# A change to a kernel

A Trainium2 kernel in raw Bass. Each change is traced through the code before it is run; then its result is given, and at the end why.

## The inputs

From the reference program:

~~~python
kernel_name = 'mk_conv_preact_d4_conv_nchw384_r4_a704d7'
~~~

The reference program's inputs, by name, type and shape:

~~~text
x: float32 [16, 96, 16, 16]
L0_conv_qkv_w: float32 [288, 96]
L0_conv_qkv_b: float32 [288]
L0_conv_proj_w: float32 [96, 96]
L0_conv_proj_b: float32 [96]
L0_conv_rpb_table: float32 [225, 12]
L0_conv_rel_index: int32 [64, 64]
L1_conv_w_qkv: float32 [96, 1152]
L1_conv_w_out: float32 [384, 96]
L1_conv_b_out: float32 [96]
L1_conv_pos_emb: float32 [15, 15]
L2_conv_w_dw: float32 [96, 1, 3, 3]
L2_conv_w_pw: float32 [96, 96, 1, 1]
L3_conv_q_w: float32 [96, 96]
L3_conv_q_gamma: float32 [96]
L3_conv_q_beta: float32 [96]
L3_conv_q_mean: float32 [96]
L3_conv_q_var: float32 [96]
L3_conv_k_w: float32 [96, 96]
L3_conv_k_gamma: float32 [96]
L3_conv_k_beta: float32 [96]
L3_conv_k_mean: float32 [96]
L3_conv_k_var: float32 [96]
L3_conv_v_w: float32 [96, 96]
L3_conv_v_gamma: float32 [96]
L3_conv_v_beta: float32 [96]
L3_conv_v_mean: float32 [96]
L3_conv_v_var: float32 [96]
L3_conv_p_w: float32 [96, 96]
L3_conv_p_gamma: float32 [96]
L3_conv_p_beta: float32 [96]
L3_conv_p_mean: float32 [96]
L3_conv_p_var: float32 [96]
~~~

## The kernel

This version passes the check below. Parts that the changes do not touch are left out, as marked.

~~~python
from contextlib import ExitStack
import numpy as np
import concourse.bass as bass
from concourse import mybir
F32 = mybir.dt.float32
BF16 = mybir.dt.bfloat16
I32 = mybir.dt.int32
ALU = mybir.AluOpType
ACT = mybir.ActivationFunctionType
AX = mybir.AxisListType
B, C, SIDE = 16, 96, 16
T = SIDE * SIDE
WIN, WT, NW = 8, 64, 4
HEADS, NP, NU, NH = 12, 3, 2, 2
# ... lines 15 to 24 left out
PAIR_COLS = 2 * WT
CONSTS = {}
_at = 0
for _name, _n in (("ident", 128), ("qmask0", NP), ("kmask0", NH), ("kmask1", NH), ("group_mean", C), ("ones", 128),
                  ("head_blocks", C), ("masks", 2 * WT), ("rows", 2), ("minus_half", 1), ("perm", NW * WT)):
# ... lines 30 to 32 left out
def constants():
    c = np.zeros((128, N_CONST), np.float32)
    p = np.arange(128)
    def put(name, value, rows=128):
        a, b = CONSTS[name]
        c[:rows, a:b] = value
    put("ident", np.eye(128))
    put("qmask0", (p[:, None] % 64 // (NH * HD0) == np.arange(NP)) * np.float32(HD0 ** -0.5))
# ... lines 41 to 43 left out
    put("group_mean", (ch[:, None] // GROUP == ch[None] // GROUP) / np.float32(GROUP * T), C)
# ... lines 45 to 51 left out
        m[w % 2, :, w // 2] = (ud & (w % 2 == 1)) | (lr & (w // 2 == 1))
    put("masks", m.reshape(128, 2 * WT) * np.float32(NEG))
    perm = np.zeros((WT, NW, WT))
    for w in range(NW):
        src = tok // WIN * WIN + (tok % WIN + w // 2 * 4) % WIN
        perm[WT - 1 - src, w, tok] = 1
    put("perm", perm.reshape(WT, NW * WT), WT)
    put("minus_half", -0.5)
    put("rows", np.stack([p, p + REL_LO], 1))
    return c
class Attention:
    def __init__(self, n, hd):
        self.n, self.hd = n, hd
# ... lines 65 to 74 stand in the diff
        return [i for i, use in enumerate(self.plan) if use[0] == "v"][j if self.wide else 0]
    def rank(self, i):
        return sum((use[0] == "v") == (self.plan[i][0] == "v") for use in self.plan[:i])
class AttentionSems:
    def __init__(self, sem, n):
        self.xn_ready = sem(f"l{n}_xn_ready")
        self.qk_ready = sem(f"l{n}_qk_ready")
        self.v_ready = sem(f"l{n}_v_ready")
        self.evac_a = sem(f"l{n}_evac_a")
        self.evac_b = sem(f"l{n}_evac_b")
        self.scores_ready = sem(f"l{n}_scores_ready")
        self.scores_free = sem(f"l{n}_scores_free")
        self.biased = sem(f"l{n}_biased")
# ... lines 88 to 91 left out
        self.probsT_sb = sem(f"l{n}_probsT_sb")
        self.pv_done = sem(f"l{n}_pv_done")
        self.divided = sem(f"l{n}_divided")
        self.turned = sem(f"l{n}_turned")
        self.heads_sb = sem(f"l{n}_heads_sb")
        self.out_ready = sem(f"l{n}_out_ready")
        self.y_ready = sem(f"l{n}_y_ready")
        self.residual = sem(f"l{n}_residual")
def build(nc, a, out):
    ctx = ExitStack()
    with ctx:
        ctx.enter_context(nc.allow_non_contiguous_dma(reason="small weights and tables, loaded once"))
        def sb(name, shape, dt=F32):
            return ctx.enter_context(nc.sbuf_tensor(name, shape, dt))
        def sem(name):
            return ctx.enter_context(nc.semaphore(name))
# ... lines 108 to 115 stand in the diff
        x = sb("x", [C, B * T])
        cst = sb("cst", [128, N_CONST])
        def const(name, rows=128):
            lo, hi = CONSTS[name]
            return cst[0:rows, lo:hi]
        ident = const("ident")
        ones = const("ones")
        w0_raw = sb("w0_raw", [C, 3, C])
        w0T = sb("w0T", [128, 2 * 128 + C])
        b0_qk = sb("b0_qk", [128, 2])
        b0_q = sb("b0_q", [128, NP])
        b0_k = sb("b0_k", [128, NH])
# ... lines 128 to 139 left out
        p1 = sb("p1", [128, NP, C])
# ... lines 141 to 173 left out
        xn = [sb(f"xn{i}", [128, T]) for i in range(2)]
        q0 = [sb(f"q0_{i}", [128, NP, T]) for i in range(2)]
        k0 = [sb(f"k0_{i}", [128, NW, NH, WT]) for i in range(2)]
        v0 = [sb(f"v0_{i}", [128, NW, NP * NU, NH * (HD0 + 1)]) for i in range(2)]
        q1 = [sb(f"q1_{i}", [128, NP, T]) for i in range(2)]
        k1 = [sb(f"k1_{i}", [128, NP, NW, NH, WT]) for i in range(2)]
        v1 = [sb(f"v1_{i}", [128, NW, NP * NU, NH * (HD1 + 1)]) for i in range(2)]
        probs = [sb(f"probs{i}", [128, NU, NP * NH, WT]) for i in range(2)]
        row_max = [sb(f"row_max{i}", [128, NU, NP * NH]) for i in range(2)]
        probsT = [sb(f"probsT{i}", [128, NP * 128]) for i in range(4)]
        inv_sum = [sb(f"inv_sum{i}", [128, 2 * HEADS]) for i in range(2)]
        headsN = [sb(f"headsN{i}", [128, INNER]) for i in range(2)]
        heads0 = [sb(f"heads0_{i}", [128, T]) for i in range(2)]
        heads1 = [sb(f"heads1_{i}", [128, NP, T]) for i in range(2)]
        act_first_exp = sb("act_first_exp", [128, 1])
        y_attn = sb("y_attn", [C, T])
        pad = [sb(f"pad{i}", [C, SIDE + 2, 2, SIDE + 2]) for i in range(2)]
        conv = [sb(f"conv{i}", [C, 2 * SIDE, SIDE]) for i in range(2)]
        xn3 = sb("xn3", [C, 2 * T])
        spike_in = sb("spike_in", [128, 2 * T], BF16)
        relu3 = [sb(f"relu3_{i}", [C, 3, 2 * T]) for i in range(2)]
        qkv3 = [sb(f"qkv3_{i}", [C, 3, 2 * T], BF16) for i in range(2)]
        relu_a = sb("relu_a", [C, 2 * T])
        rounded_a = sb("rounded_a", [C, 2 * T])
        rounded = sb("rounded", [C, 2 * T])
# ... lines 199 to 202 left out
        spike_a = sb("spike_a", [128, 2 * T], BF16)
        y3 = sb("y3", [C, 2 * T])
        y_out = [sb(f"y_out{i}", [C, 2 * T]) for i in range(2)]
# ... lines 206 to 217 left out
        gn_step = sem("gn_step")
# ... lines 219 to 221 left out
        L0, L1 = Attention(0, HD0), Attention(1, HD1)
        L0.s, L1.s = AttentionSems(sem, 0), AttentionSems(sem, 1)
        N_X = 4
        def wait(eng, s, v):
            if not (isinstance(v, int) and v <= 0):
                return eng.wait_ge(s, v)
        def x_of(s, n=1):
            return x[:, bass.ds(s * T, n * T)]
# ... lines 230 to 233 left out
        def x_in_of(L, s):
            return (x_turned if L.wide else x)[:, bass.ds(s * T, T)]
# ... lines 236 to 239 left out
        def shifted_pieces(image_like, turned):
            half = WIN // 2
            rolled = turned.rearrange("c (b y x) -> c b y x", b=2, x=WIN)
            pieces = []
            for rows, rows_rolled in ((slice(half, SIDE), slice(0, SIDE - half)), (slice(0, half), slice(SIDE - half, SIDE))):
                lines = image_like.rearrange("c (y x) -> c y x", x=SIDE)[:, rows]
# ... lines 246 to 251 left out
        def _(sp):
# ... lines 253 to 255 left out
            for i in range(N_X):
                sp.dma_start(x[:, i * n * T:(i + 1) * n * T].rearrange("c (b t) -> c b t", t=T),
# ... lines 258 to 267 left out
        def first_loads():
            yield w0_raw[:, :, :], a["L0_conv_qkv_w"].rearrange("(t o) i -> o t i", o=C)
            bias_qk = a["L0_conv_qkv_b"].rearrange("(t p u e) -> u p e t", t=3, p=NP, u=NU)[:, :, :, 0:2]
            for u in range(NU):
                for p in range(NP + 1):
                    at_ = u * 64 + p * NH * HD0
                    yield b0_qk[at_:at_ + NH * HD0, :], bias_qk[u, p % NP]
# ... lines 275 to 277 left out
        def late_loads():
            yield w1[0:C, :], a["L1_conv_w_qkv"]
            yield p1[:, :, :], a["L1_conv_w_out"].rearrange("(p r) c -> r p c", p=NP)
# ... lines 281 to 299 left out
        zero_buffers = [w0T[:, :], p0T[C:, :], *(t[C:, :] for t in xn), *(t[C:, :] for t in heads0),
# ... lines 301 to 317 left out
        def dve_prepare(dve):
# ... lines 319 to 331 left out
            lo = CONSTS["rows"][0]
# ... lines 333 to 340 left out
            step(nc.vector.tensor_tensor(bias1[:, :, :], ps_mix[:, 0:2 * WT].rearrange("p (j k) -> p j k", j=2),
# ... lines 342 to 344 left out
            for u in range(NU):
                step(nc.vector.tensor_copy(
                    w0T[0:C, 0:256].rearrange("c (t u r) -> c u t r", t=2, u=NU)[:, u, :, 0:48].rearrange("c t (p e) -> c t p e", p=NP),
                    bank[0][0:C, 0:2 * C].rearrange("c (t p u e) -> c u t p e", t=2, p=NP, u=NU)[:, u]))
            step(nc.vector.tensor_copy(w0T[0:C, 256:], bank[0][0:C, 2 * C:3 * C]))
            dve.wait_ge(pe_prep, PE_P0)
            step(nc.vector.tensor_copy(p0T[0:C, :], bank[1][0:C, 0:C]))
# ... lines 352 to 355 left out
            def bias_banks(first, end):
                for i in range(first, end):
# ... lines 358 to 360 left out
                    src = bank[2 + i][0:WT, 0:n * 3 * HEADS].rearrange("q (k part g) -> q g k part", k=n, part=3)
# ... lines 362 to 382 left out
            w3 = bank[1][0:C, C:5 * C]
# ... lines 384 to 389 left out
            step(nc.vector.tensor_scalar(q_mean[:, 2:3], bank[0][0:C, 0:1], 1.0 / (C * C), 1e-5, ALU.mult, ALU.max))
# ... lines 391 to 401 left out
            step(nc.vector.tensor_copy(pwT[:, :], bank[0][0:C, C:2 * C]))
# ... lines 403 to 406 left out
        def pe_prepare(pe):
            pe.wait_ge(table_in, TABLE_IN)
            pe.wait_ge(pos_in, 16 * WIN)
            for w in range(NW):
                for yb in range(2):
                    for xb in range(2):
# ... lines 413 to 415 left out
                        last = nc.tensor.matmul(block44(ps_mix[c * WT:(c + 1) * WT, j * WT:(j + 1) * WT], yb, xb),
                                                const("perm", WT)[:, w * WT:(w + 1) * WT],
                                                block44(pos[:, :], yb, xb ^ (w // 2)), start=True, stop=True)
            last.then_inc(pe_prep, 1)
            pe.wait_ge(w_in, W_IN)
            for t in range(3):
                last = nc.tensor.transpose(bank[0][0:C, t * C:(t + 1) * C], w0_raw[:, t, :], ident[0:C, 0:C])
            last.then_inc(pe_prep, 1)
            nc.tensor.transpose(bank[1][0:C, 0:C], p0_raw[:, :], ident[0:C, 0:C]).then_inc(pe_prep, 1)
            pe.wait_ge(dve_prep, done["onehot"])
            for i, k0_ in enumerate(range(0, WT, BIAS_KEYS)):
# ... lines 427 to 429 left out
                for k in range(k0_, min(k0_ + BIAS_KEYS, WT)):
                    for t, n in ((0, REL_LO), (1, REL - REL_LO)):
                        sel = onehot[0:n, t, :].rearrange("r (q k) -> r q k", k=WT)[:, :, k]
                        last = nc.tensor.matmul(bank[2 + i][0:WT, (k - k0_) * 3 * HEADS:(k - k0_ + 1) * 3 * HEADS],
                                                sel, table_parts[0:n, t, :, :], start=(t == 0), stop=(t == 1))
                last.then_inc(pe_prep, 1)
            pe.wait_ge(dve_prep, done["pw_u"])
            nc.tensor.transpose(bank[0][0:C, C:2 * C], pw_u[:, :], ident[0:C, 0:C]).then_inc(pe_prep, 1)
        def pe_late_weights(pe):
            pe.wait_ge(dve_prep, done["pw_abs"])
            for j in range(4):
                last = nc.tensor.transpose(bank[1][0:C, (1 + j) * C:(2 + j) * C], w3_raw[:, j, :], ident[0:C, 0:C])
            last.then_inc(pe_prep, 1)
            nc.tensor.matmul(bank[0][0:C, 0:1], ones[0:C, 0:C], pw_abs[:, :], start=True, stop=True).then_inc(pe_prep, 1)
        STEPS = 8
        SPAN = T // 2
        HB = B // 2
        def gn_count(layer, half):
            return layer * 2 + half + 1
        def dve_stats(dve, layer, s, n=1):
            for j in range(n):
                nc.vector.bn_stats(stats[:, bass.ds((s + j) * 6, 6)], (x_turned if layer == 1 else x)[:, bass.ds((s + j) * T, T)]).then_inc(stat, 1)
        def dve_group_norm(dve, layer, half):
            n = [(gn_count(layer, half) - 1) * STEPS]
            def step(ins):
                n[0] += 1
                ins.then_inc(gn_step, 1)
                dve.wait_ge(gn_step, n[0])
            dve.wait_ge(stat, layer * B + (half + 1) * HB)
# ... lines 459 to 467 left out
            dve.wait_ge(gn_pe, gn_count(layer, half))
            step(nc.vector.tensor_scalar(gn_mean[:, of], ps_mix[0:C, 0:HB], float(SPAN), None, ALU.mult))
            step(nc.vector.tensor_scalar(gn_negmean[:, of], gn_mean[:, of], -1.0, None, ALU.mult))
            step(nc.vector.tensor_tensor(gn_m2[:, :], gn_mean[:, of], gn_mean[:, of], ALU.mult))
            step(nc.vector.tensor_tensor(gn_var[:, :], ps_mix[0:C, HB:2 * HB], gn_m2[:, :], ALU.subtract))
        def pool_group_norm(pool, layer, half):
            n = gn_count(layer, half)
            of = slice(half * HB, (half + 1) * HB)
            pool.wait_ge(gn_step, n * STEPS)
# ... lines 477 to 482 left out
        def gn_ready(eng, layer, half):
            eng.wait_ge(gn_done, 2 * gn_count(layer, half))
        def pe_group_norm(pe, layer, half):
            pe.wait_ge(gn_step, (gn_count(layer, half) - 1) * STEPS + 4)
            nc.tensor.matmul(ps_mix[0:C, 0:2 * HB], const("group_mean", C), gn_in[:, :], start=True, stop=True).then_inc(gn_pe, 1)
        def bank_of(L, parity, i):
            b = (i + parity * len(L.plan)) % 2
            before = sum(L.plan[j][2] for j in range(i) if (j + parity * len(L.plan)) % 2 == b)
            return b, before
        def evacs(L, parity):
            tot = [0, 0]
            for i, use in enumerate(L.plan):
                tot[(i + parity * len(L.plan)) % 2] += use[2]
            return tot
        def evac_before(L, s, parity, b):
            both = evacs(L, 0)[b] + evacs(L, 1)[b]
            if isinstance(s, int):
                return s // 2 * both + (evacs(L, 0)[b] if s % 2 else 0)
            return s.pair * both + (evacs(L, 0)[b] if parity else 0)
        class Sample:
            def __init__(self, pair, parity):
                self.pair, self.parity = pair, parity
            def __add__(self, n):
                return self.pair * 2 + (self.parity + n)
            __radd__ = __add__
            def __mul__(self, n):
                return self.pair * (2 * n) + self.parity * n
            __rmul__ = __mul__
            def shift(self, n):
                return Sample(self.pair + (self.parity + n) // 2, (self.parity + n) % 2)
        def moved(s, n):
            return s + n if isinstance(s, int) else s.shift(n)
        def parity(s):
            return s % 2 if isinstance(s, int) else s.parity
        def win_count(s, w):
            return s * NW + (w + 1)
# ... lines 519 to 522 left out
        def evacuated(eng, L, s, i):
            par = parity(s)
            b, before = bank_of(L, par, i)
            eng.wait_ge(evac_sem(L, par, i), evac_before(L, s, par, b) + before + L.plan[i][2])
        def pe_qkv(pe, L, s, i0, i1):
            par = parity(s)
            if i0 == 0:
                pe.wait_ge(L.s.xn_ready, s + 1)
            for i in range(i0, i1):
                kind, j, _ = L.plan[i]
                b, before = bank_of(L, par, i)
                wait(pe, evac_sem(L, par, i), evac_before(L, s, par, b) + before)
                o = ps_qkv[b]
                if kind != "v":
                    w = w1 if L.wide else w0T
                    for half in {"q": (0,), "k": (1,), "qk": (0, 1)}[kind]:
                        col = half * (INNER if L.wide else 128) + j * 128
                        last = nc.tensor.matmul(o[:, half * T:(half + 1) * T], w[:, col:col + 128], xn[par][:, :],
                                                start=True, stop=True)
                    last.then_inc(L.s.qk_ready, 1)
                    continue
                n = NP * NU * L.hd
                w_v = (w1[:, 2 * INNER:3 * INNER] if L.wide else w0T[:, 256:]).rearrange("i (g h d) -> i h g d", h=NH, d=L.hd)
                windows = range(2 * j, 2 * j + 2) if L.wide else range(NW)
                for at_, w in enumerate(windows):
                    for h in range(NH):
                        last = nc.tensor.matmul(o[h * WT:(h + 1) * WT, at_ * n:(at_ + 1) * n], xn[par][:, w * WT:(w + 1) * WT],
                                                w_v[:, h], start=True, stop=True)
                last.then_inc(L.s.v_ready, 1)
        def pe_scores(pe, L, s, j):
# ... lines 553 to 555 left out
            free = wait(pe, L.s.biased, pair_count(s, j - 1))
            if free is not None:
                free.then_inc(L.s.scores_free, 1)
            par = parity(s)
            for p in range(NP):
                for c in range(2):
                    w = 2 * j + c
                    for u in range(NU):
                        rows = slice(u * 64, (u + 1) * 64)
                        q = (q1 if L.wide else q0)[par][rows, p, w * WT:(w + 1) * WT]
                        k = k1[par][rows, p, w, :, :] if L.wide else k0[par][rows, w, :, :]
                        one = nc.tensor.matmul(ps_scores[c * WT:(c + 1) * WT, u, p * 128:(p + 1) * 128], q, k,
                                               start=True, stop=True)
                        if p == NP - 1 and c == 1:
# ... lines 570 to 578 stand in the diff
            par, n = parity(s), NH * (L.hd + 1)
            if L.wide:
                evacuated(pe, L, s, L.v_index(j))
                wait(pe, L.s.divided, pair_count(s, j - 1))
            elif j == 0:
                evacuated(pe, L, s, L.v_index(0))
                wait(pe, L.s.divided, s * 1)
            for g in range(NP * NU):
                p, u = g // NU, g % NU
                for c in range(2):
                    at_ = (0 if L.wide else j * NP * NU * n) + g * n
                    v = (v1 if L.wide else v0)[par][:, 2 * j + c, g, :]
                    last = nc.tensor.matmul(ps_heads[c * WT:(c + 1) * WT, at_:at_ + n],
                                            probsT[2 * j + u][:, p * 128 + c * WT:p * 128 + (c + 1) * WT], v,
                                            start=True, stop=True)
            last.then_inc(L.s.pv_done, 1)
        def head_count(L, s, j):
            return pair_count(s, j) if L.wide else s + 1
        def heads_before(L, s, j, n):
# ... lines 598 to 616 stand in the diff
                    last = nc.tensor.matmul(o, p1[:, p, :], heads1[parity(s)][:, p, :], start=(p == 0), stop=(p == NP - 1))
            else:
                last = nc.tensor.matmul(o, p0T[:, :], image_of_windows(heads0[parity(s)][:, :]), start=True, stop=True)
            last.then_inc(L.s.out_ready, 1)
        def act_norm(act, L, s):
            act.wait_ge(gn_done, 2 * gn_count(L.n, 0))
            if isinstance(s, int) and s < 2 and L.n:
                act.wait_ge(L0.s.v_ready, (B - 1 + s) * L0.v_uses)
            wait(act, L.s.v_ready, s * L.v_uses - L.v_uses)
            src = x_in_of(L, s) if L.wide else windows_of_image(x_in_of(L, s))
            dst = xn[parity(s)][0:C, :]
            nc.scalar.activation(dst if L.wide else dst.rearrange("c (b y x) -> c b y x", b=2, x=WIN), src, ACT.Identity,
                                 bias=gn_shift[:, bass.ds(s * 1, 1)],
                                 scale=gn_rstd[:, bass.ds(s * 1, 1)]).then_inc(L.s.xn_ready, 1)
# ... lines 631 to 644 stand in the diff
            wait(act, L.s.residual, s * 4)
            nc.scalar.activation(y_attn[:, :], ps_mix[0:C, 0:T], ACT.Identity,
                                 bias=(p1_b if L.wide else p0_b)[:, 0:1]).then_inc(L.s.y_ready, 1)
        def evac_q(eng, L, s, i, j, slot):
            par = parity(s)
            b, _ = bank_of(L, par, i)
            if L.wide:
                src, dst = ps_qkv[b][:, 0:T], q1[par][:, j, :]
                if eng == "act":
                    return nc.scalar.activation(dst, src, ACT.Copy, scale=HD1 ** -0.5)
                return nc.vector.tensor_scalar(dst, src, HD1 ** -0.5, None, ALU.mult)
            src, dst = ps_qkv[b][:, 0:T], q0[par][:, slot, :]
            lo = CONSTS["qmask0"][0] + slot
            scale, bias = cst[:, lo:lo + 1], b0_q[:, slot:slot + 1]
            if eng == "act":
                return nc.scalar.activation(dst, src, ACT.Identity, scale=scale, bias=bias)
            return nc.vector.tensor_scalar(dst, src, scale, bias, ALU.mult, ALU.add)
        def evac_k(eng, L, s, i, j, h):
            par = parity(s)
            b, _ = bank_of(L, par, i)
            src = by_window(ps_qkv[b][:, T:2 * T])
# ... lines 666 to 673 left out
            if eng == "act":
                return nc.scalar.activation(dst, src, ACT.Identity, scale=scale, bias=bias)
            return nc.vector.tensor_scalar(dst, src, scale, bias, ALU.mult, ALU.add)
        def evac_v(eng, L, s, i, j, h):
            par = parity(s)
            b, _ = bank_of(L, par, i)
            rows, n = slice(h * WT, (h + 1) * WT), (2 if L.wide else NW) * NP * NU
            src = ps_qkv[b][rows, 0:n * L.hd].rearrange("k (g d) -> k g d", d=L.hd)
            dst = (v1 if L.wide else v0)[par][rows, 2 * j:2 * j + (2 if L.wide else NW), :, h * (L.hd + 1):h * (L.hd + 1) + L.hd]
            dst = dst.rearrange("k w g d -> k (w g) d")
            return nc.scalar.copy(dst, src) if eng == "act" else nc.vector.tensor_copy(dst, src)
        def evacuate(eng, who, L, s, i, first=0, end=99):
            kind, j, _ = L.plan[i]
            if kind == "v":
                todo = [lambda h=h: evac_v(who, L, s, i, j, h) for h in range(NH)]
            else:
                todo = []
                if kind != "k":
                    todo += [lambda h=h: evac_q(who, L, s, i, j, h) for h in range(L.slots)]
                if kind != "q":
                    todo += [lambda h=h: evac_k(who, L, s, i, j, h) for h in range(NH)]
            if first == 0 and kind == "v":
                eng.wait_ge(L.s.v_ready, s * L.v_uses + (L.rank(i) + 1))
                wait(eng, L.s.pv_done, pair_count(s, -3))
            elif first == 0:
                eng.wait_ge(L.s.qk_ready, s * L.qk_uses + (L.rank(i) + 1))
# ... lines 700 to 706 stand in the diff
                dve.wait_ge(L0.s.transposed, win_count(B - 1, 2 * j + 1))
            scores = ps_scores[:, :, 0:NP * NH * WT]
            if L.wide:
                scores = scores.rearrange("r u (g k) -> r u g k", k=WT)
                out = probs[j][:, :, :, :]
                b = bias1[:, j, :].unsqueeze(1).unsqueeze(1).broadcast_to([128, NU, NP * NH, WT])
            else:
                out = probs[j][:, :, :, :].rearrange("r u (p h) k -> r u p (h k)", p=NP)
# ... lines 715 to 720 stand in the diff
        def dve_heads(dve, L, s, j):
            dve.wait_ge(L.s.pv_done, pair_count(s, j))
            wait(dve, L.s.turned, heads_before(L, s, j, 2))
            groups = HEADS if L.wide else 2 * HEADS
            src = ps_heads[:, 0:groups * (L.hd + 1)].rearrange("q (g d) -> q g d", g=groups)
            dst = head_buffer(L, s, j)[:, 0:groups * L.hd].rearrange("q (g d) -> q g d", g=groups)
            inv = inv_sum[j if L.wide else parity(s)][:, 0:groups]
            nc.vector.reciprocal(inv, src[:, :, L.hd]).then_inc(L.s.inverted, 1)
            dve.wait_ge(L.s.inverted, head_count(L, s, j))
            nc.vector.tensor_tensor(dst, src[:, :, 0:L.hd], inv.unsqueeze(2).broadcast_to([128, groups, L.hd]),
                                    ALU.mult).then_inc(L.s.divided, 1)
        def dve_new_x(dve, L, s):
            dve.wait_ge(L.s.residual, s * 4 + 4)
            dve_stats(dve, L.n + 1, s)
        def by_row(r):
            return r.unsqueeze(2).broadcast_to([128, NP * NH, WT])
        def pool_shift(pool, L, s, w):
            if w % 2 == 0:
                pool.wait_ge(L.s.maxed, pair_count(s, w // 2))
            unit = probs[w // 2][:, w % 2, :, :]
            nc.gpsimd.tensor_tensor(unit, unit, by_row(row_max[w // 2][:, w % 2, :]),
                                    ALU.subtract).then_inc(L.s.shifted, 1)
        def pool_residual(pool, L, s):
            pool.wait_ge(L.s.y_ready, s + 1)
            pool.wait_ge(gn_done, 2 * gn_count(L.n, 0))
            y = shifted_pieces(x_of(s), y_attn[:, :]) if L.wide else shifted_pieces(y_attn[:, :], x_in_of(L1, s))
            for (straight, turned), (old, new) in zip(y, shifted_pieces(x_of(s), x_in_of(L1, s))):
                if L.wide:
                    nc.gpsimd.tensor_tensor(old, turned, new, ALU.add).then_inc(L.s.residual, 1)
                else:
                    nc.gpsimd.tensor_tensor(new, straight, old, ALU.add).then_inc(L.s.residual, 1)
        def pair_at(s, j):
            return moved(s, j // 2), j % 2
        def pe_sample(pe, L, s, prev, nxt, nxt2):
            pe_scores(pe, L, s, 1)
            if prev:
# ... lines 757 to 770 stand in the diff
            if nxt and L.wide:
                pe_qkv(pe, L, moved(s, 1), L.v_index(1), L.v_index(1) + 1)
            pe_transpose(pe, L, s, 2)
# ... lines 774 to 819 stand in the diff
            for w in (2, 3):
                pool_shift(pool, L, s, w)
            if prev == 2:
                pool_residual(pool, L, moved(s, -2))
            if nxt:
                for w in (0, 1):
                    pool_shift(pool, L, moved(s, 1), w)
        def attention_loop(eng, L, body, half_norm):
            body(eng, L, 0, 0, True, True)
            if half_norm:
                half_norm(eng, L.n, 1)
            body(eng, L, 1, 1, True, True)
            if eng is nc.scalar:
                gn_ready(eng, L.n, 1)
            with eng.Fori(0, B // 2 - 2) as i:
                for par in range(2):
                    body(eng, L, Sample(i + 1, par), 2, True, True)
            if half_norm:
                half_norm(eng, L.n + 1, 0)
            body(eng, L, B - 2, 2, True, False)
# ... lines 840 to 846 stand in the diff
            pe_group_norm(pe, layer, half)
        def pe_last(pe, L):
            pe_out(pe, L, B - 2)
            if L.wide:
                pe_turn(pe, L, B - 1, 0)
            pe_turn(pe, L, B - 1, 1)
            pe_out(pe, L, B - 1)
        def act_last(act, L):
            act_out(act, L, B - 2)
            if L.wide:
                act_heads(act, L, B - 1, 0)
            act_heads(act, L, B - 1, 1)
            act_out(act, L, B - 1)
        def pe_first(pe, L, before):
            if before:
                pe_values(pe, before, B - 1, 1)
            last_qk = L.qk_indices()[-1] + 1
            pe_qkv(pe, L, 0, 0, last_qk)
            if before:
# ... lines 866 to 872 stand in the diff
                evacuate(act, "act", L, 0, i)
# ... lines 874 to 880 stand in the diff
                dve_heads(dve, before, B - 1, 1)
            evacuate(dve, "dve", L, 0, L.v_index(0))
            dve_scores(dve, L, 0, 0)
            if L.wide:
                evacuate(dve, "dve", L, 0, L.v_index(1))
            if before:
                dve_new_x(dve, before, B - 2)
                dve_new_x(dve, before, B - 1)
        def pool_first(pool, L, before):
            if before:
                pool_residual(pool, before, B - 2)
            for w in (0, 1):
# ... lines 893 to 896 left out
        N2 = 2 * T
# ... lines 898 to 915 left out
        def act_pad(act, j, par):
            for k in range(2):
                s = j * 2 + k
                act.wait_ge(gn_done, 2 * gn_count(2, 0))
                nc.scalar.activation(pad[par][:, 1:SIDE + 1, k, 1:SIDE + 1], image(x_of(s)), ACT.Identity,
                                     bias=gn_shift[:, bass.ds(s, 1)], scale=gn_rstd[:, bass.ds(s, 1)]).then_inc(l2_norm, 1)
        def tap_of(par, t):
            rows = pad[par][:, :, :, :].rearrange("c y b x -> c (y b) x")
            return rows[:, t // 3 * 2:t // 3 * 2 + 2 * SIDE, t % 3:t % 3 + SIDE]
        DVE_TAPS = 9 - PE_TAPS
        def dve_depthwise(dve, j, par):
            dve.wait_ge(l2_norm, j * 2 + 2)
            wait(dve, l2_pw, j - 1)
# ... lines 929 to 936 left out
        def pe_pointwise(pe, j, par):
            pe.wait_ge(l2_norm, j * 2 + 2)
            wait(pe, l2_y, j - 1)
            o = bank[par][0:C, :].rearrange("c (y x) -> c y x", x=SIDE)
# ... lines 941 to 943 left out
            nc.tensor.matmul(bank[par][0:C, :], pwT[:, :], conv[par][:, :, :].rearrange("c y x -> c (y x)"),
                             start=False, stop=True).then_inc(l2_pw, 1)
        def act_l2_out(act, j, par):
            act.wait_ge(l2_pw, j + 1)
            wait(act, l2_res, j - 1)
            nc.scalar.copy(y_out[par][:, :].rearrange("c (b y x) -> c y b x", b=2, x=SIDE),
                           bank[par][0:C, :].rearrange("c (y b x) -> c y b x", b=2, x=SIDE)).then_inc(l2_y, 1)
        def pool_l2_residual(pool, j, par):
            pool.wait_ge(l2_y, j + 1)
            pool.wait_ge(gn_done, 2 * gn_count(2, 0))
# ... lines 954 to 957 left out
        def act_l2(act, j, par, nxt, nxt2):
            act_l2_out(act, j, par)
            if nxt2:
                act_pad(act, j + 2, par)
        def dve_l2(dve, j, par, nxt, nxt2):
            if nxt:
                dve_depthwise(dve, j + 1, 1 - par)
            if not (isinstance(j, int) and j == 0):
                dve_l2_stats(dve, j - 1)
            if not nxt:
                dve_l2_stats(dve, j)
        def pool_l2(pool, j, par, nxt, nxt2):
            pool_l2_residual(pool, j, par)
        def pe_l2(pe, j, par, nxt, nxt2):
            if nxt:
                pe_pointwise(pe, j + 1, 1 - par)
        l3 = {n: sem("l3_" + n) for n in ("norm", "spike_a0", "spike", "qkv", "relu", "round_a", "round",
                                          "turned", "turned_sb", "kv", "kv_step", "attn", "relu_a", "round_b",
# ... lines 976 to 978 left out
        def act_l3_norm(act, j, par):
            wait(act, l3["spike_a0"], j * 1)
            for k in range(2):
                s = j * 2 + k
                act.wait_ge(gn_done, 2 * gn_count(3, 0))
                nc.scalar.activation(xn3[:, k * T:(k + 1) * T], x_of(s), ACT.Relu, bias=gn_shift[:, bass.ds(s, 1)],
                                     scale=gn_rstd[:, bass.ds(s, 1)]).then_inc(l3["norm"], 1)
        def dve_l3_spike(dve, j, par):
# ... lines 987 to 989 left out
            wait(dve, l3["qkv"], j * 3)
            nc.vector.tensor_scalar(spike_in[0:C, :], rounded[:, :], ROUND, None, ALU.subtract).then_inc(l3["spike"], 1)
        def pe_l3_qkv(pe, j, par):
            pe.wait_ge(l3["spike"], j + 1)
            wait(pe, l3["relu"], j * 3)
            if isinstance(j, int) and j == 0:
                pe.wait_ge(l2_y, PAIRS)
            for i in range(3):
                for part in range(3):
                    last = nc.tensor.matmul(bank[i][0:C, :], w3_parts[:, part, i * C:(i + 1) * C], spike_in[:, :],
                                            start=(part == 0), stop=(part == 2))
                last.then_inc(l3["qkv"], 1)
        def act_l3_relu(act, j, par):
            for i in range(3):
                act.wait_ge(l3["qkv"], j * 3 + (i + 1))
                if i == 0:
                    wait(act, l3["round"], j * 3 - 3)
                nc.scalar.activation(relu3[par][:, i, :], bank[i][0:C, :], ACT.Relu, bias=bn_b[:, i:i + 1],
                                     scale=bn_s4[:, i:i + 1]).then_inc(l3["relu"], 1)
        def dve_l3_round(dve, j, par):
            for i in range(3):
# ... lines 1011 to 1013 left out
                if i == 0:
                    wait(dve, l3["attn"], j - 1)
                nc.vector.tensor_scalar(qkv3[par][:, i, :], relu3[par][:, i, :], ROUND, None, ALU.subtract).then_inc(l3["round"], 1)
        turned = bank[3][:, :].bitcast(BF16)[:, 0:8 * C].rearrange("t (k b c) -> t k b c", k=2, c=C)
        def pe_l3_turn(pe, j, par):
            pe.wait_ge(l3["round"], j * 3 + 3)
            wait(pe, l3["turned_sb"], j)
            for k in range(2):
                for b in range(4):
                    last = nc.tensor.transpose(turned[:, k, b, :], qkv3[par][:, 1 + k, b * 128:(b + 1) * 128], ident_b[:, :])
            last.then_inc(l3["turned"], 1)
        def act_l3_turn(act, j, par):
            act.wait_ge(l3["turned"], j + 1)
            wait(act, l3["kv"], j)
            nc.scalar.copy(kvT[:, :, :, :], turned).then_inc(l3["turned_sb"], 1)
        def pe_l3_kv(pe, j, par):
            pe.wait_ge(l3["turned_sb"], j + 1)
            wait(pe, l3["kv_step"], j * 4)
            for b in range(4):
                last = nc.tensor.matmul(bank[4][0:C, b // 2 * C:(b // 2 + 1) * C], kvT[:, 0, b, :], kvT[:, 1, b, :],
                                        start=(b % 2 == 0), stop=(b % 2 == 1))
            last.then_inc(l3["kv"], 1)
        def dve_l3_kv(dve, j, par):
# ... lines 1037 to 1042 left out
            step(nc.vector.tensor_tensor(kv[:, :, :], bank[4][0:C, 0:2 * C].rearrange("d (b e) -> d b e", b=2),
                                         const("head_blocks", C).unsqueeze(1).broadcast_to([C, 2, C]), ALU.mult))
            wait(dve, l3["attn"], j)
# ... lines 1046 to 1048 left out
        def pe_l3_attn(pe, j, par):
            pe.wait_ge(l3["kv_step"], j * 4 + 4)
            wait(pe, l3["relu_a"], j)
            for b in range(2):
                for part in range(2):
                    last = nc.tensor.matmul(bank[5][0:C, b * T:(b + 1) * T], kv_parts[:, part, b, :],
                                            qkv3[par][:, 0, b * T:(b + 1) * T], start=(part == 0), stop=(part == 1))
            last.then_inc(l3["attn"], 1)
        def act_l3_attn(act, j, par):
            act.wait_ge(l3["attn"], j + 1)
            wait(act, l3["round_b"], j)
            nc.scalar.activation(relu_a[:, :], bank[5][0:C, :], ACT.Relu, scale=ATTN_SCALE).then_inc(l3["relu_a"], 1)
        def dve_l3_attn(dve, j, par):
            dve.wait_ge(l3["relu_a"], j + 1)
            wait(dve, l3["spike_a"], j)
            nc.vector.tensor_scalar(rounded_a[:, :], relu_a[:, :], 4.0, ROUND, ALU.min, ALU.add).then_inc(l3["round_b"], 1)
            dve.wait_ge(l3["round_b"], j + 1)
            wait(dve, l3["proj"], j)
            nc.vector.tensor_scalar(spike_a[0:C, :], rounded_a[:, :], ROUND, None, ALU.subtract).then_inc(l3["spike_a"], 1)
        def pe_l3_proj(pe, j, par):
            pe.wait_ge(l3["spike_a"], j + 1)
            wait(pe, l3["y"], j)
            for part in range(3):
                last = nc.tensor.matmul(bank[6][0:C, :], w3_parts[:, part, 3 * C:4 * C], spike_a[:, :],
                                        start=(part == 0), stop=(part == 2))
            last.then_inc(l3["proj"], 1)
        def act_l3_proj(act, j, par):
            act.wait_ge(l3["proj"], j + 1)
            wait(act, l3["out"], j)
            nc.scalar.activation(y3[:, :], bank[6][0:C, :], ACT.Identity, bias=bn_b[:, 3:4],
                                 scale=bn_s4[:, 3:4]).then_inc(l3["y"], 1)
        def pool_l3_out(pool, j, par):
            pool.wait_ge(l3["y"], j + 1)
            wait(pool, stored[par], j * 8 - par * 8)
            pool.wait_ge(gn_done, 2 * gn_count(3, 0))
            nc.gpsimd.tensor_tensor(y_out[par][:, :], y3[:, :], x_pair(j), ALU.add).then_inc(l3["out"], 1)
        def sp_l3(sp, j, par, nxt, nxt2):
# ... lines 1086 to 1088 left out
        def pe_l3(pe, j, par, nxt, nxt2):
            pe_l3_attn(pe, j, par)
            if nxt:
                pe_l3_turn(pe, j + 1, 1 - par)
                pe_l3_kv(pe, j + 1, 1 - par)
            if nxt2:
                pe_l3_qkv(pe, j + 2, par)
            pe_l3_proj(pe, j, par)
        def act_l3(act, j, par, nxt, nxt2):
            if nxt2:
                act_l3_norm(act, j + 2, par)
            act_l3_attn(act, j, par)
            if nxt:
                act_l3_turn(act, j + 1, 1 - par)
            if nxt2:
                act_l3_relu(act, j + 2, par)
            act_l3_proj(act, j, par)
        def dve_l3(dve, j, par, nxt, nxt2):
            if nxt2:
                dve_l3_spike(dve, j + 2, par)
            dve_l3_attn(dve, j, par)
            if nxt:
                dve_l3_kv(dve, j + 1, 1 - par)
            if nxt2:
                dve_l3_round(dve, j + 2, par)
        def pool_l3(pool, j, par, nxt, nxt2):
            pool_l3_out(pool, j, par)
        @block.vector
        def _(dve):
# ... lines 1118 to 1124 left out
            dve_first(dve, L0, None)
            attention_loop(dve, L0, dve_sample, dve_group_norm)
            dve_first(dve, L1, L0)
            attention_loop(dve, L1, dve_sample, dve_group_norm)
            dve_heads(dve, L1, B - 1, 1)
            dve_depthwise(dve, 0, 0)
            dve_new_x(dve, L1, B - 2)
            dve_new_x(dve, L1, B - 1)
# ... lines 1133 to 1140 left out
        def _(pe):
# ... lines 1142 to 1149 left out
            pe_first(pe, L0, None)
            attention_loop(pe, L0, pe_sample, pe_attention_norm)
            pe_first(pe, L1, L0)
            attention_loop(pe, L1, pe_sample, pe_attention_norm)
            pe_values(pe, L1, B - 1, 1)
            pe_last(pe, L1)
# ... lines 1156 to 1163 left out
        def _(act):
            act.wait_ge(table_in, TABLE_IN)
            nc.scalar.activation(act_first_exp[:, :], cst[:, 0:1], ACT.Exp).then_inc(first_exp, 1)
            act.wait_ge(dve_prep, done["all"])
            act.wait_ge(late_in, LATE_IN)
            act_first(act, L0, None)
            attention_loop(act, L0, act_sample, None)
            act_first(act, L1, L0)
            attention_loop(act, L1, act_sample, None)
            act_last(act, L1)
# ... lines 1174 to 1189 left out
        def _(pool):
# ... lines 1191 to 1200 left out
            pool_first(pool, L0, None)
            attention_loop(pool, L0, pool_sample, pool_group_norm)
            pool_first(pool, L1, L0)
            attention_loop(pool, L1, pool_sample, pool_group_norm)
            for s in (B - 2, B - 1):
                pool_residual(pool, L1, s)
# ... lines 1207 to 1227 left out
~~~

## The check

Each version is built for the chip and then run in the instruction-level simulator with its race detector on. The run must end, and the outputs must be finite and agree with the reference within bounds. A version can fail by a data race, a semaphore race, a deadlock, NaN or inf, wrong values, a read of memory that it has not written, or a refusal by the build. The simulator fills memory that was never written with NaN and refuses most reads of bytes that still belong to an earlier tile.

## Change 1, to the kernel above

~~~diff
--- before.py
+++ after.py
@@ -65,10 +65,9 @@
         self.wide = hd == HD1
         self.slots = 1 if self.wide else NP
         self.plan = [("qk", 0, 3), ("qk", 1, 3), ("v", 0, 2), ("qk", 2, 3), ("v", 1, 2)] if self.wide else \
-            [("q", 0, 3), ("v", 0, 2), ("k", 0, 2)]
+            [("q", 0, 3), ("k", 0, 2), ("v", 0, 2)]
         self.qk_uses = 3 if self.wide else 2
         self.v_uses = 2 if self.wide else 1
-        self.ahead2 = 2 if self.wide else 1
     def qk_indices(self):
         return [i for i, use in enumerate(self.plan) if use[0] != "v"]
     def v_index(self, j):
@@ -108,8 +107,7 @@
         ps_scores = ctx.enter_context(nc.psum_tensor("ps_scores", [128, 2, 512], F32))
         bank = [ps_scores[:, i, :] for i in range(2)]
         bank += [ctx.enter_context(nc.psum_tensor(f"bank{i}", [128, 512], F32)) for i in range(2, 8)]
-        ps_probsT = bank[2]
-        ps_headsT = bank[3]
+        ps_probsT = bank[2:4]
         ps_heads = bank[4]
         ps_qkv = bank[5:7]
         ps_mix = bank[7]
@@ -570,9 +568,9 @@
                             one.then_inc(L.s.scores_ready, 1)
         def pe_transpose(pe, L, s, w):
             pe.wait_ge(L.s.shifted, win_count(s, w))
-            wait(pe, L.s.probsT_sb, win_count(s, w - 1))
+            wait(pe, L.s.probsT_sb, win_count(s, w - 2))
             for p in range(NP):
-                last = nc.tensor.transpose(ps_probsT[:, p * 128:(p + 1) * 128], probs[w // 2][:, w % 2, 2 * p:2 * p + 2, :], ident)
+                last = nc.tensor.transpose(ps_probsT[w % 2][:, p * 128:(p + 1) * 128], probs[w // 2][:, w % 2, 2 * p:2 * p + 2, :], ident)
             last.then_inc(L.s.transposed, 1)
         def pe_values(pe, L, s, j):
             pe.wait_ge(L.s.probsT_sb, win_count(s, 2 * j + 1))
@@ -598,19 +596,24 @@
             return pair_count(s, j - n) if L.wide else s + (1 - n)
         def head_buffer(L, s, j):
             return headsN[j if L.wide else parity(s)]
+        def pe_mix_normed(pe, L, s, first_late):
+            pe.wait_ge(gn_step, (gn_count(L.n, 1) + (isinstance(s, int) and s >= first_late)) * STEPS)
         def pe_turn(pe, L, s, j):
             pe.wait_ge(L.s.divided, head_count(L, s, j))
             wait(pe, L.s.heads_sb, heads_before(L, s, j, 1))
+            if j == 1:
+                wait(pe, L.s.y_ready, s * 1)
+            pe_mix_normed(pe, L, s, B - 3)
             rows = 128 if L.wide else C
             for p in range(NP if L.wide else 2):
-                last = nc.tensor.transpose(ps_headsT[0:rows, p * 128:(p + 1) * 128],
+                last = nc.tensor.transpose(ps_mix[0:rows, p * 128:(p + 1) * 128],
                                            head_buffer(L, s, j)[:, p * rows:(p + 1) * rows], ident)
             last.then_inc(L.s.turned, 1)
         def pe_out(pe, L, s):
-            pe.wait_ge(L.s.heads_sb, head_count(L, s, 1))
+            turned = moved(s, 1) if L.wide and not (isinstance(s, int) and s >= B - 2) else s
+            pe.wait_ge(L.s.heads_sb, head_count(L, turned, 1 if turned is s else 0))
             wait(pe, L.s.y_ready, s * 1)
-            half_norms = gn_count(L.n, 1) + (isinstance(s, int) and s >= B - 4)
-            pe.wait_ge(gn_step, half_norms * STEPS)
+            pe_mix_normed(pe, L, s, B - 4)
             o = ps_mix[0:C, 0:T]
             if L.wide:
                 for p in range(NP):
@@ -631,14 +634,14 @@
         def act_exp(act, L, s, w):
             act.wait_ge(L.s.transposed, win_count(s, w))
             wait(act, L.s.pv_done, pair_count(s, w // 2 - 2))
-            nc.scalar.activation(probsT[w][:, :], ps_probsT[:, 0:NP * 128], ACT.Exp).then_inc(L.s.probsT_sb, 1)
+            nc.scalar.activation(probsT[w][:, :], ps_probsT[w % 2][:, 0:NP * 128], ACT.Exp).then_inc(L.s.probsT_sb, 1)
         def act_heads(act, L, s, j):
             act.wait_ge(L.s.turned, head_count(L, s, j))
             if L.wide:
                 nc.scalar.copy(heads1[parity(s)][:, :, j * PAIR_COLS:(j + 1) * PAIR_COLS],
-                               ps_headsT[:, 0:NP * PAIR_COLS].rearrange("r (p q) -> r p q", p=NP)).then_inc(L.s.heads_sb, 1)
+                               ps_mix[:, 0:NP * PAIR_COLS].rearrange("r (p q) -> r p q", p=NP)).then_inc(L.s.heads_sb, 1)
             else:
-                nc.scalar.activation(heads0[parity(s)][0:C, :], ps_headsT[0:C, 0:T], ACT.Identity,
+                nc.scalar.activation(heads0[parity(s)][0:C, :], ps_mix[0:C, 0:T], ACT.Identity,
                                      bias=b0_v[:, 0:1]).then_inc(L.s.heads_sb, 1)
         def act_out(act, L, s):
             act.wait_ge(L.s.out_ready, s + 1)
@@ -700,7 +703,7 @@
                 wait(eng, L.s.scores_ready, s * NW - NW)
             for one in todo[first:end]:
                 one().then_inc(evac_sem(L, parity(s), i), 1)
-        def dve_scores(dve, L, s, j):
+        def dve_scores(dve, L, s, j, between=None):
             dve.wait_ge(L.s.scores_ready, win_count(s, 2 * j + 1))
             wait(dve, L.s.transposed, win_count(s, 2 * j - 3))
             if isinstance(s, int) and s == 0 and L.n:
@@ -715,6 +718,8 @@
                 scores = scores.rearrange("r u (p k) -> r u p k", p=NP)
                 b = bias0[:, :, :].rearrange("r (p u h) k -> r u p (h k)", p=NP, u=NU)
             nc.vector.tensor_tensor(out, scores, b, ALU.add).then_inc(L.s.biased, 1)
+            if between:
+                evacuate(dve, "dve", L, *between)
             dve.wait_ge(L.s.biased, pair_count(s, j))
             nc.vector.tensor_reduce(row_max[j][:, :, :].rearrange("r u g -> r (u g)"),
                                     probs[j][:, :, :, :].rearrange("r u g k -> r (u g) k"), AX.X, ALU.max).then_inc(L.s.maxed, 1)
@@ -757,14 +762,14 @@
                 pe_values(pe, L, moved(s, -1), 1)
             if nxt:
                 pe_qkv(pe, L, moved(s, 1), L.v_index(0), L.v_index(0) + 1)
+            if prev and L.wide:
+                pe_turn(pe, L, moved(s, -1), 0)
             pe_transpose(pe, L, s, 0)
-            if nxt:
-                pe_qkv(pe, L, moved(s, 1), L.v_index(0) + 1, L.v_index(0) + 2)
+            if nxt and L.wide:
+                pe_qkv(pe, L, moved(s, 1), L.v_index(0) + 1, L.v_index(1))
+            pe_transpose(pe, L, s, 1)
             if prev == 2:
                 pe_out(pe, L, moved(s, -2))
-            pe_transpose(pe, L, s, 1)
-            if prev and L.wide:
-                pe_turn(pe, L, moved(s, -1), 0)
             if nxt:
                 pe_scores(pe, L, moved(s, 1), 0)
             pe_values(pe, L, s, 0)
@@ -774,46 +779,37 @@
             if nxt2:
                 pe_qkv(pe, L, moved(s, 2), 0, 1)
             pe_transpose(pe, L, s, 3)
-            if nxt2 and L.wide:
-                pe_qkv(pe, L, moved(s, 2), 1, 2)
             if prev:
                 pe_turn(pe, L, moved(s, -1), 1)
+            if nxt2:
+                pe_qkv(pe, L, moved(s, 2), 1, 2)
         def act_sample(act, L, s, prev, nxt, nxt2):
-            late = L.v_index(0) + 1
+            if prev and L.wide:
+                act_heads(act, L, moved(s, -1), 0)
             act_exp(act, L, s, 0)
-            if nxt:
-                evacuate(act, "act", L, moved(s, 1), late, 0, 1)
+            if nxt and L.wide:
+                evacuate(act, "act", L, moved(s, 1), L.v_index(0) + 1)
             act_exp(act, L, s, 1)
-            if nxt:
-                evacuate(act, "act", L, moved(s, 1), late, 1)
+            if nxt2:
+                act_norm(act, L, moved(s, 2))
             if prev == 2:
                 act_out(act, L, moved(s, -2))
-            if nxt2:
-                act_norm(act, L, moved(s, 2))
-            if prev and L.wide:
-                act_heads(act, L, moved(s, -1), 0)
             act_exp(act, L, s, 2)
             if nxt2:
-                evacuate(act, "act", L, moved(s, 2), 0, 0, 1)
+                evacuate(act, "act", L, moved(s, 2), 0)
             act_exp(act, L, s, 3)
-            if nxt2:
-                evacuate(act, "act", L, moved(s, 2), 0, 1)
-                if L.wide:
-                    evacuate(act, "act", L, moved(s, 2), 1)
             if prev:
                 act_heads(act, L, moved(s, -1), 1)
+            if nxt2:
+                evacuate(act, "act", L, moved(s, 2), 1)
         def dve_sample(dve, L, s, prev, nxt, nxt2):
-            dve_scores(dve, L, s, 1)
+            dve_scores(dve, L, s, 1, (moved(s, 1), L.v_index(0)) if nxt else None)
             if prev:
                 dve_heads(dve, L, moved(s, -1), 1)
             if nxt:
-                evacuate(dve, "dve", L, moved(s, 1), L.v_index(0))
-            if nxt:
-                dve_scores(dve, L, moved(s, 1), 0)
+                dve_scores(dve, L, moved(s, 1), 0, (moved(s, 1), L.v_index(1)) if L.wide else None)
             if L.wide:
                 dve_heads(dve, L, s, 0)
-                if nxt:
-                    evacuate(dve, "dve", L, moved(s, 1), L.v_index(1))
             if prev == 2:
                 dve_new_x(dve, L, moved(s, -2))
         def pool_sample(pool, L, s, prev, nxt, nxt2):
@@ -840,7 +836,7 @@
             body(eng, L, B - 1, 2, False, False)
         def pe_attention_norm(pe, layer, half):
             if half == 0:
-                pe.wait_ge((L0, L1)[layer - 1].s.y_ready, B - 4)
+                pe.wait_ge((L0, L1)[layer - 1].s.heads_sb, head_count((L0, L1)[layer - 1], B - 4, 1))
             else:
                 if layer:
                     pe.wait_ge(L0.s.y_ready, B)
@@ -866,7 +862,7 @@
                 pe_last(pe, before)
             pe_scores(pe, L, 0, 0)
             pe_qkv(pe, L, 0, last_qk, len(L.plan))
-            pe_qkv(pe, L, 1, 0, L.ahead2)
+            pe_qkv(pe, L, 1, 0, 2)
         def act_first(act, L, before):
             act_norm(act, L, 0)
             for i in L.qk_indices():
@@ -874,7 +870,7 @@
             if before:
                 act_last(act, before)
             act_norm(act, L, 1)
-            for i in range(L.ahead2):
+            for i in range(2):
                 evacuate(act, "act", L, 1, i)
         def dve_first(dve, L, before):
             if before:
~~~

### Trace

**1. Hunks in order.**
- Narrow plan becomes q, k, v, and `ahead2` goes.
- `ps_probsT` becomes banks 2 and 3, and `ps_headsT` goes.
- `pe_transpose` alternates banks and waits `win_count(s, w - 2)`.
- `pe_turn` now writes `ps_mix` (bank 7) and waits `y_ready` only `if j == 1`, plus `pe_mix_normed`. `pe_out` has a new `heads_sb` target.
- `act_exp` and `act_heads` read the new banks.
- `dve_scores` gains `between`, an evacuation between the bias add and the max.
- `pe_sample`, `act_sample` and `dve_sample` are reordered.
- `pe_attention_norm` half 0 waits `heads_sb` instead of `y_ready`.
- `pe_first` and `act_first` go two uses ahead for both layers.

**2. Narrow plan: do bank counts still hold?** Parity 0 puts q in b0, k in b1, v in b0. Parity 1 puts q in b1, k in b0, v in b1. For s=2, q in b0 follows k of sample 1 (ACT evacuation), k in b1 follows v of sample 1 (DVE), and v in b0 follows its own q. Each is waited through `evac_before(...) + before`, computed from the plan. `v_index(0)` is 2. `xn` reuse waits `v_ready` at `(s-1)*v_uses`; v is now the last use, so q and k reads precede it on PE, and the skill page on TensorE states that matmuls complete in program order. These counts agree.

**3. First trip, narrow.** `last_qk` is 2, so PE issues q, k of sample 0, then `pe_scores(0,0)`, then v. DVE first evacuates v, which needs PE to pass scores. Scores wait on `biased` at 0 (skipped) and on evacuations. The lines that name those evacuations (553 to 555) are left out. Nothing printed makes PE need DVE there, so no cycle shows. `pe_qkv(1, 0, 2)` matches ACT's `range(2)`. Sample 0 then issues index 2 for sample 1. Wide: indices 0 and 1 ahead, then 2, 3 and 4 in sample 0. All uses appear once, in plan order.

**4. Two probability banks.** `pe_transpose(s,2)` writes bank 2 after `probsT_sb` reaches window 0 of s; `pe_transpose(s,0)` waits window (s-1,2). Across layers the first two transposes have no wait, but `pe_values(before, 15, 1)` stands earlier on PE and waits `win_count(15,3)`, so both L0 reads are over. The new operand is a [128,128] fp32 slice inside one bank. The banks close.

**5. `between`.** DVE in sample s: bias add, then evacuate v0 of s+1, which waits `v_ready` and `pv_done >= 2s`. PE supplies these at `pe_values(s-1,1)` and then `pe_qkv(s+1, v_index(0))`, right after `pe_scores(s,1)`. In the wide layer the former needs the `divided` count of (s-1,0), done by DVE in the preceding sample. Wide v1 of s+1 is waited for in `dve_scores(s+1,0)`; PE reaches it after `pe_values(s,0)`, which needs windows 0 and 1 and `divided` for (s-1,1), and DVE does that `dve_heads` earlier. No cycle.

**6. ACT order, middle sample s.** Wide: heads(s-1,0), exp 0, evac index 3, exp 1, norm, out(s-2), exp 2, evac, exp 3, heads(s-1,1), evac. PE: turn(s-1,0), transpose 0, qkv index 3, transpose 1, out(s-2), scores, values, v1, transpose 2, qkv 0, transpose 3, turn(s-1,1), qkv 1. The orders correspond. `act_out(s-2)` also waits `residual`, raised by `pool_residual(s-3)` in the previous pool sample. No deadlock shows.

**7. Bank 7, steady state, wide.** Every PE write must follow ACT's read of the preceding contents.
- turn(s-1,0) follows turn(s-2,1): `heads_before(s-1,0,1)` covers (s-2,1).
- out(s-2) follows turn(s-1,0): `turned = moved(s, 1)` makes the target (s-1,0).
- turn(s-1,1) follows out(s-2): `wait(pe, L.s.y_ready, s * 1)` asks s-1 outputs, including s-2.

In sample 2 the values are `heads_sb` 3 for out(0) (with pair counts of s*2+j+1, as the uses imply), then `y_ready` 1 for turn(1,1). The cycle is guarded.

**8. Bank 7, narrow and group norms.** turn(s-1) waits `y_ready` s-1, and out(s-2) waits `heads_sb` s-1. In L0's tail: out(14), turn(15,1) waiting `y_ready` 15, out(15) waiting `heads_sb` 16; ordered. Half 0 of the next norm falls after body 13, whose last use of the bank is turn(12,1); the new wait is `head_count(.., 12, 1)`. After it, turn(13) and out(12) are late (13 >= B-3, 12 >= B-4) and wait the DVE steps. Half 1 of L1 waits `L0.s.y_ready, B`. These hold.

**9. Bank 7, the wide tail: who orders `pe_last`?** The unchanged function runs `pe_out(pe, L, B - 2)` and then, `if L.wide`, `pe_turn(pe, L, B - 1, 0)`. In the loop a j=0 turn follows a j=1 turn; here it follows an output product.
- out(14): `s >= B - 2`, so it waits `heads_sb` for (14,1), count 30; writes `ps_mix[0:C, 0:T]`; increments `out_ready` to 15.
- turn(15,0) waits `divided` 31 (DVE's `dve_heads(15,0)` in body 15); `heads_sb` at pair_count(15,-1) = 30, already met by out(14); and `gn_step` 40, reached by the norm before body 14. `if j == 1` is false, so `y_ready` is not waited.
- It then transposes into `ps_mix[0:128, 0:384]`.

ACT's reader is `act_out(14)`: `out_ready` 15, `residual` 56, then a read of `ps_mix[0:C, 0:T]` and `y_ready` to 15. Could any of the turn's waits imply that read? None is raised after `act_out(14)`: `divided` is DVE's and independent of it, and `heads_sb` 30 precedes it on ACT. PE's only wait for `y_ready` 15 is in turn(15,1), after the overwrite. So PE writes and ACT reads the same bytes of bank 7 unordered. The skill page on PSUM says such same-bank access by two engines is a collision, not arbitrated.

**10. The rest of the tail.** turn(15,1) waits `heads_sb` 31 and `y_ready` 15; out(15) waits `heads_sb` 32. Those are guarded, and ACT's list out(14), heads(15,0), heads(15,1), out(15) matches PE, so the tail does not hang.

**11. Weighing.** No earlier deadlock or legality fault appeared in the printed lines. The missing order in step 9 exists on every schedule: the overwritten output of sample 14 could also go wrong in value, but the race detector should meet the unordered pair first. Forecast: a data race on `ps_mix` at the end of L1.

Verdict before the run: it fails with a data race (chance of passing: 4 in 100).

### Result

The version failed with a data race.

~~~text
PsumBankConflict: PSUM bank conflict (core 0): Activation READ(bank7) and the earlier PE WRITE(bank7) both use PSUM bank 7, partitions 0-31, and nothing orders them: the earlier instruction is PE instruction #2649 and engine Activation is only synchronized with PE instructions through #2646.
Prior Instruction I-2985 :  PE Matmult out=[dt.float32@bank7_set+256:[[512, 128], [1, 128]]] in=[dt.float32@cst_set:[[842, 128], [1, 128]], dt.float32@headsN0_set+256:[[384, 128], [1, 128]]] start_tensor_calc=True stop_tensor_calc=True is_transpose=True tile_size=(128, 128) tile_position=(0, 0)  update:S[l1_turned]++1
Current Instruction I-3921 : ACT Activation wait:S[l1_residual]>=56 out=[dt.float32@y_attn_set:[[256, 96], [1, 256]]] in=[dt.float32@bank7_set:[[512, 96], [1, 256]], dt.float32@p1_b_set:[[1, 96], [1, 1]], 1, 0] func=ActivationFunctionType.Identity  update:S[l1_y_ready]++1
~~~

## Trying a fix

Step 9 found it. ACT's read waiting `residual` 56 is `act_out(14)`, synchronized through PE #2646; write #2649, raising `l1_turned`, is the third transpose of turn(15,0). That turn needs `y_ready` 15, `B - 1`; waiting in `pe_last` leaves loop turns unchanged.

~~~diff
--- before.py
+++ after.py
@@ -845,4 +845,5 @@
             pe_out(pe, L, B - 2)
             if L.wide:
+                pe.wait_ge(L.s.y_ready, B - 1)
                 pe_turn(pe, L, B - 1, 0)
             pe_turn(pe, L, B - 1, 1)
~~~

The wait puts all transposes of turn(15,0) after ACT's read for out(14). It cannot form a cycle: out(14) is already issued, `act_out(14)` comes first in `act_last`, and its `residual` 56 comes from `pool_residual(13)` in sample 15. The increment to 16 needs out(15), ordered after this wait. The remaining bank 7 uses looked guarded. The main risk is a second fault in left-out lines that this race hid. Chance of passing: 90 in 100.

The patched version passed the check.

The run confirms that the wait orders turn(15,0) after `act_out(14)` and that no fault hid behind the race in the simulator; the patched version was not run on a chip. It cures the fault, adding only order that the shared bank needs. PE can no longer start these transposes while ACT reads out(14). Extending `if j == 1:` in `pe_turn` to sample `B - 1` is another place for the wait.

## Why change 1 failed

The deciding rule, from the Trainium skill's page on PSUM, is that accesses by two engines to one bank and quadrant must be ordered. Before the change, turns wrote `ps_headsT` and output products wrote `ps_mix`, in separate banks, so the tail needed no such wait. On a chip the collision is not arbitrated, and columns overwritten before the read would spoil sample 14.

The trace in hindsight. Step 9 decided it, with the right pair of instructions. Its counts recount: `divided` 31, `heads_sb` 30, `gn_step` 5*8 = 40, and 384 columns written. One sentence of it is false: turn(15,1) is not PE's only wait for `y_ready` 15, since out(15) waits for the same count through `wait(pe, L.s.y_ready, s * 1)`. Both waits come after the overwrite, so the finding stands.

Step 3 left the scores waits open because those lines are left out, and step 7 inferred `pair_count` from its uses; the 30 and 31 of step 9 rest on the same reading. The patched version keeps the narrow plan, the two probability banks, `between` and the ACT reordering, so in the simulator its pass supports steps 2 to 6. Step 10 holds: the patched version keeps the tail's order, and it ended. The wrong value for sample 14 mentioned in step 11 was not observed, and the patch removes its cause.

To carry over. When two tenants are merged into one PSUM bank, walk the unrolled tail as well as the loop: for each write to a quadrant that the other engine reads, find a wait, direct or through a chain of waits, that puts it after the other engine's read of the previous contents, since a wait left out because the loop's order made it unnecessary may be missing where the tail's order differs.
